# A change to a kernel

A Trainium2 kernel in raw Bass. Each change is traced through the code before it is run; then its result is given, and at the end why.

## The inputs

The reference program's inputs, by name, type and shape:

~~~text
x: float32 [2, 512, 128]
cond_1024: float32 [2, 128]
L0_cond_weight: float32 [128, 128]
L0_attn_w_qkv: float32 [384, 128]
L0_attn_w_out: float32 [128, 128]
L0_cond2_W_router: float32 [8, 256]
L0_cond2_router_bias: float32 [8]
L0_cond2_s_w1: float32 [2, 256, 128]
L0_cond2_s_w3: float32 [2, 256, 128]
L0_cond2_s_w2: float32 [2, 128, 256]
L0_cond2_r_w1: float32 [8, 128, 128]
L0_cond2_r_w2: float32 [8, 128, 128]
L0_ffn_W1: float32 [128, 32]
L0_ffn_b1: float32 [32]
L0_ffn_W2: float32 [32, 8]
L0_ffn_b2: float32 [8]
L0_ffn_Wa: float32 [8, 128, 512]
L0_ffn_Wb: float32 [8, 512, 128]
~~~

## The kernel

This version passes the check below. Parts that the changes do not touch are left out, as marked.

~~~python
import numpy as np
from contextlib import ExitStack
import concourse.bass as bass
from concourse import mybir
ALU = mybir.AluOpType
ACT = mybir.ActivationFunctionType
AX = mybir.AxisListType
F32 = mybir.dt.float32
F32R = mybir.dt.float32r
BF16 = mybir.dt.bfloat16
U32 = mybir.dt.uint32
P = 128
B, S, D = 2, 512, 128
NT = B * S
H, HD = 16, 8
HG = 4
NG = H // HG
GROUPS = B * NG
KB = S // P
VC = 2 * HD
MXU = 12
STU = 6
BIG = -1.0e30
BANK = 512
EXPERTS, SHARED, HID_S, HID_R = 8, 2, 256, 128
ZONES, TOPZ, DFF, RH = 8, 3, 512, 32
MX_UNITS = [(0, (0, 1)), (0, (2, 3)), (1, (0, 1)), (1, (2, 3))] + \
           [(qb, (j,)) for qb in (2, 3) for j in range(HG)]
SH_UNITS = SHARED * HID_S // P
EXP_UNITS = SH_UNITS + EXPERTS
ZM = DFF // P
FFN_UNITS = TOPZ * ZM
E_TOTAL = B * EXP_UNITS
STEPS = B * TOPZ
UNITS = [u for b in range(B) for u in
         [("shared", b, i) for i in range(SH_UNITS)] + [("routed", b, e) for e in range(EXPERTS)]] + \
        [("zone", b, i) for b in range(B) for i in range(FFN_UNITS)]
N_UNITS = len(UNITS)
AHEAD = MXU + 9
ST_ORDER = [("project", 1, 0), ("project", 1, 1), ("exp", 0, 0), ("exp", 0, 1)]
for _n in range(GROUPS):
    ST_ORDER += [("exp", _n, 2), ("exp", _n, 3)] + ([("stack", 2 * _n + 2, 0)] if _n in (1, 2) else [])
    ST_ORDER += [("exp", _n, 4), ("exp", _n, 5)] + ([("stack", 2 * _n + 3, 0)] if _n in (1, 2) else [])
    ST_ORDER += [("exp", _n + 1, 0), ("exp", _n + 1, 1)] if _n + 1 < GROUPS else []
RING = 3
LO_POOL = range(EXP_UNITS + SH_UNITS)
LAG = 3
ZSLOTS = 4
UP_COLS = SHARED * 2 * HID_S + EXPERTS * HID_R
DN_COLS = (SH_UNITS + EXPERTS) * D
C_SEL, C_ID, C_MASK, C_ONE, C_END = 0, 512, 640, 768, 769
W_OUT, W_R, W_RT, W_RB, W_IOTA, W_Z1, W_Z2, W_B1, W_B2 = 0, 128, 136, 168, 176, 184, 216, 224, 225
W_END = W_B2 + ZONES
def f32_of(ap):
    return ap.bitcast(F32)
def spread(units, others):
    total = sum(c for c, _ in others)
    order, done, k = [], 0.0, 0
    for cost, what in others:
        while k < len(units) and done >= k * total / len(units):
            order.append(units[k])
            k += 1
        order.append(what)
        done += cost
    return order + units[k:]
def program(nc, io, scratch, out):
    ctx = ExitStack()
    with ctx:
        def sb(name, shape, dt=F32):
            return ctx.enter_context(nc.sbuf_tensor("t_" + name, shape, dt))
        def sem(name):
            return ctx.enter_context(nc.semaphore(name))
        psum = ctx.enter_context(nc.psum_tensor("psum", [P, 8, BANK], F32))
        MX, ST, PV, QM = psum[:, 0:2, :], psum[:, 2:6, :], psum[:, 6, :], psum[:, 7, :]
        OUT, MISC = psum[:, 7, :], psum[:, 6, :]
# ... lines 76 to 92 left out
        q_pad = [sb(f"q_pad{s}", [P, HG, S], F32R) for s in range(2)]
# ... lines 94 to 114 left out
        rope_c, rope_s = [raw[:, at + B * S:at + B * S + S], o_sb[1][:]], [packed_sum[:], packed_out[:]]
        roped = x1[:].rearrange("p (i t) -> p i t", i=2)
        qk_hi = dn_hi[:, 0:2 * S].rearrange("p (i t) -> p i t", i=2)
        qk_lo = dn_lo[:, 0:2 * S].rearrange("p (i t) -> p i t", i=2)
# ... lines 119 to 149 left out
        zexp = sb("zexp", [1, B, TOPZ])
        zsum = sb("zsum", [1, B])
        zinv = sb("zinv", [1, B])
        zw = sb("zw", [1, B, TOPZ])
        ones_row = sb("ones_row", [1, P])
        zw_all = sb("zw_all", [P, B, TOPZ])
        names = """
            ld_cond ld_x1 ld_proj ld_rot ld_const ld_raw ld_small ld_zones
            pads_early ys_ready sq_ready dsum_ready dvar_ready dinv_ready xs_ready cond_ready xc_ready
            qk_ready v_ready v_copied rope_ready roped_ready hi_ready lo_ready sel_zero pad0_zero pads_zero v_ones
            const_ready rep_ready rep_copied mx_full mx_reduced mhi_ready m_ready qm_full qm_copied st_full
            exp_done masked pv_full pv_copied packed
            temb_ready w_hi w_lo inv_ready onorm_ready proj_ready x1_ready x1_hi_ready x1_lo_ready
            ld_sele sele_zero sele_ready gates_zero logits expneg gate_step gate_ready gateT_full gateT_copied
            up_full act_done silu_done h_ready hi_done lo_done down_done x2_ready x2_hi_ready x2_lo_ready
            x12_ready z_hid z_tanh z_logit z_step z_diff z_exp z_w z_bc z_all a_hi b_hi a_lo b_lo y_ready stored_y
            euler_ready""".split()
        sems = {n: sem(n) for n in names}
        (ld_cond, ld_x1, ld_proj, ld_rot, ld_const, ld_raw, ld_small, ld_zones,
         pads_early, ys_ready, sq_ready, dsum_ready, dvar_ready, dinv_ready, xs_ready, cond_ready, xc_ready,
         qk_ready, v_ready, v_copied, rope_ready, roped_ready, hi_ready, lo_ready, sel_zero, pad0_zero, pads_zero,
         v_ones, const_ready, rep_ready, rep_copied, mx_full, mx_reduced, mhi_ready, m_ready, qm_full, qm_copied,
         st_full, exp_done, masked, pv_full, pv_copied, packed,
         temb_ready, w_hi, w_lo, inv_ready, onorm_ready, proj_ready, x1_ready, x1_hi_ready, x1_lo_ready,
         ld_sele, sele_zero, sele_ready, gates_zero, logits, expneg, gate_step, gate_ready, gateT_full, gateT_copied,
         up_full, act_done, silu_done, h_ready, hi_done, lo_done, down_done, x2_ready, x2_hi_ready, x2_lo_ready,
         x12_ready, z_hid, z_tanh, z_logit, z_step, z_diff, z_exp, z_w, z_bc, z_all, a_hi, b_hi, a_lo, b_lo, y_ready,
         stored_y, euler_ready) = (sems[n] for n in names)
        q_padded = [sem(f"q_padded{s}") for s in range(2)]
        k_padded = [sem(f"k_padded{s}") for s in range(2)]
        stored = [sem(f"stored{s}") for s in range(2)]
        block = ctx.enter_context(nc.Block())
        def cols(b):
            return slice(b * S, (b + 1) * S)
        def up_cols(kind, i):
            if kind == "shared":
                e, m = divmod(i, HID_S // P)
                return [(2 * e + t) * HID_S + m * P for t in range(2)]
            return [SHARED * 2 * HID_S + i * P]
        def dn_col(kind, i):
            return i * D if kind == "shared" else (SH_UNITS + i) * D
        chunks = [(up_hi, up_lo, c, c) for c in range(0, UP_COLS, S)] + \
                 [(dn_hi, dn_lo, c, UP_COLS + c) for c in range(0, DN_COLS, S)]
        def pair_of(i):
            r = i % RING
            return psum[:, 2 * r:2 * r + 2, :]
        def slot_of(*item):
            return 2 * (ST_ORDER.index(item) % 2)
        def run(extras, i):
            for what in extras.get(i, []):
                what()
        @block.sync
        def _(sp):
# ... lines 203 to 211 left out
            sp.dma_start(gate_rows[:], io["sel_e"]).then_inc(ld_sele, 16)
            def pad_q(n):
                s = n % 2
                sp.wait_ge(rep_copied, 2 * n + 1)
                if n >= 2:
                    sp.wait_ge(mx_full, (n - 1) * MXU)
                for j in range(HG):
                    q = slice(32 * j, 32 * j + 32)
                    sp.dma_start(f32_of(q_pad[s][q, j, :]), f32_of(stacked[q, 2 * n, :])).then_inc(q_padded[s], 16)
            def pad_k(n):
                s = n % 2
                sp.wait_ge(rep_copied, 2 * n + 2)
                if n >= 2:
                    sp.wait_ge(st_full, (n - 1) * STU)
                for j in range(HG):
                    q = slice(32 * j, 32 * j + 32)
                    sp.dma_start(f32_of(k_pad[s][q, j, :]), f32_of(stacked[q, 2 * n + 1, :])).then_inc(k_padded[s], 16)
            def store_sums(n):
                sp.wait_ge(pv_copied, n + 1)
                sp.dma_start(scratch[n], o_sb[n % 2][:]).then_inc(stored[n % 2], 16)
            sp.wait_ge(pad0_zero, 1)
            pad_q(0)
            sp.wait_ge(pads_zero, 1)
            pad_k(0)
            pad_q(1)
            pad_k(1)
            pad_q(2)
            for n in range(GROUPS):
                if n + 3 < GROUPS:
                    pad_q(n + 3)
                if n + 2 < GROUPS:
                    pad_k(n + 2)
                store_sums(n)
                if n == 0:
                    sp.wait_ge(v_ready, B)
                    sp.wait_ge(roped_ready, 2 * B)
                    sp.dma_start(raw[:], io["experts"]).then_inc(ld_raw, 16)
                if n % NG == NG - 1:
# ... lines 250 to 269 left out
        def _(pool):
            G = nc.gpsimd
# ... lines 272 to 274 left out
            last.then_inc(pads_early, 1)
            G.memset(f32_of(sel[:]), 0.0).then_inc(sel_zero, 1)
            G.memset(dexp[:], -0.5).then_inc(sq_ready, 1)
            pool.wait_ge(ld_cond, 48)
            G.tensor_tensor(w_cond_sq, w_cond, w_cond, ALU.mult).then_inc(sq_ready, 1)
            pool.wait_ge(sq_ready, 2)
            pool.wait_ge(dvar_ready, 1)
            G.tensor_tensor(dinv[:], dvar[:], dexp[:], ALU.pow).then_inc(dinv_ready, 1)
            G.memset(f32_of(k_pad[0][:]), 0.0)
            G.memset(v_all[:], 1.0).then_inc(v_ones, 1)
            G.memset(f32_of(q_pad[1][:]), 0.0)
            G.memset(f32_of(k_pad[1][:]), 0.0).then_inc(pads_zero, 1)
            G.memset(ones_row[:], 1.0)
            G.memset(euler[:], float(np.e)).then_inc(euler_ready, 1)
            def split_low(k):
                hi, lo, c, at_ = chunks[k]
                pool.wait_ge(w_hi, k + 1)
                if k == UP_COLS // S:
                    pool.wait_ge(rep_ready, 2 * GROUPS)
                G.tensor_tensor(lo[:, c:c + S], raw[:, at_:at_ + S], f32_of(hi[:, c:c + S]),
                                ALU.subtract).then_inc(w_lo, 1)
            for i in range(2):
                pool.wait_ge(rope_ready, 4 + 2 * i + 2)
                pool.wait_ge(lo_ready, 2)
                G.tensor_tensor(roped[:, i, :], rope_c[i], rope_s[i], ALU.add).then_inc(roped_ready, 1)
            for n in range(GROUPS):
                for c in range(3):
                    pool.wait_ge(exp_done, STU * n + 2 * c + 2)
                    for o in ((0,) if c < 2 else (0, 3 * P)):
                        tri = probs[n % 2][:, c, :, o:o + P]
                        last = G.affine_select(out=tri, in_=tri, compare_op=ALU.is_ge, fill=0.0, base=0,
                                               pattern=[[0, HG], [1, P]], channel_multiplier=-1)
                    last.then_inc(masked, 1)
                    if n == 0 and c < 2:
                        pool.wait_ge(hi_ready, 2 + c + 1)
                        pool.wait_ge(rep_ready, 2 * NG)
                        G.tensor_tensor(qk_lo[:, c, :], roped[:, c, :], f32_of(qk_hi[:, c, :]),
                                        ALU.subtract).then_inc(lo_ready, 1)
                    for k in SPLITS.get((n, c), []):
                        split_low(k)
                if n == 4:
                    pool.wait_ge(rep_ready, 2 * GROUPS)
                    G.memset(f32_of(sel_e), 0.0).then_inc(sele_zero, 1)
                if n == GROUPS - 2:
                    for b in range(B):
                        pool.wait_ge(mx_full, GROUPS * MXU)
                        G.memset(f32_of(gates_t[b]), 0.0).then_inc(gates_zero, 1)
            for i in LO_POOL:
                pool.wait_ge(hi_done, i + 1)
                if i >= RING:
                    pool.wait_ge(down_done, i - RING + 1)
                G.tensor_tensor(h_lo[i % RING], hidden[i % RING], f32_of(h_hi[i % RING]),
                                ALU.subtract).then_inc(lo_done, 1)
            for b in range(B):
                pool.wait_ge(x1_ready, b + 1)
                pool.wait_ge(x2_ready, b + 1)
                G.tensor_tensor(x12[:, b, :], x1[:, cols(b)], x2[:, b, :], ALU.add).then_inc(x12_ready, 1)
                pool.wait_ge(z_diff, b + 1)
                G.tensor_tensor(zexp[:, b, :], euler[0:1, 0, 0:TOPZ], zdiff[:, b, :], ALU.pow).then_inc(z_exp, 1)
                for k in range(TOPZ):
                    z = b * TOPZ + k
                    w = zone_w[z % ZSLOTS]
                    zone = G.value_load(zidx[0:1, b, k:k + 1], min_val=0, max_val=ZONES - 1)
                    pool.wait_ge(a_hi, z + 1)
                    G.tensor_tensor(w[:, 1, :], zone_a[:, bass.ds(zone, 1), :], f32_of(w[:, 0, :]),
                                    ALU.subtract).then_inc(a_lo, 1)
                    pool.wait_ge(z_all, b + 1)
                    G.tensor_tensor(w[:, 2, :], zone_b[:, bass.ds(zone, 1), :],
                                    zw_all[:, b, k:k + 1].broadcast_to([P, DFF]), ALU.mult).then_inc(b_hi, 1)
        @block.vector
        def _(dve):
            V = nc.vector
            V.memset(f32_of(q_pad[0][:]), 0.0).then_inc(pad0_zero, 1)
            dve.wait_ge(ld_cond, 48)
            V.tensor_scalar(ys[:], cond[:], float(np.float32(1.0) / np.sqrt(np.float32(D))), None,
# ... lines 350 to 353 left out
            dve.wait_ge(dsum_ready, 1)
            V.tensor_scalar(dvar[:], QM[:, 0:B], 1e-8, None, ALU.add).then_inc(dvar_ready, 1)
            dve.wait_ge(dinv_ready, 1)
            def modulate(b):
                dve.wait_ge(cond_ready, b + 1)
                V.tensor_scalar(xc[:, b, :], PV, dinv[:, b:b + 1], None, ALU.mult).then_inc(xc_ready, 1)
            def rotate(b, i):
                dve.wait_ge(qk_ready, 2 * b + i + 1)
                if b:
                    dve.wait_ge(roped_ready, i + 1)
                V.tensor_tensor(rope_c[i], ST[:, 2 * i, :], cos_t, ALU.mult).then_inc(rope_ready, 1)
                V.tensor_tensor(rope_s[i], ST[:, 2 * i + 1, :], sin_t, ALU.mult).then_inc(rope_ready, 1)
            def reduce_max(n, u):
                s = n % 2
                qb, heads = MX_UNITS[u]
                width = P * (qb + 1)
                dve.wait_ge(mx_full, MXU * n + u + 1)
                for i, j in enumerate(heads):
                    scores = MX[:, u % 2, i * 2 * P:i * 2 * P + width]
                    last = V.tensor_tensor_reduce(scores, scores,
                                                  causal[:, S - width:S], 1.0, 3 * BIG, ALU.add, ALU.max,
                                                  row_max[s][:, qb, j:j + 1])
                last.then_inc(mx_reduced, 1)
            def place_max(n):
                s = n % 2
                dve.wait_ge(mx_reduced, MXU * (n + 1))
                if n >= 2:
                    dve.wait_ge(qm_full, n - 1)
                else:
                    dve.wait_ge(pads_early, 1)
                V.tensor_scalar(max_pad[s][:, :, :, 0], row_max[s][:], -1.0, None, ALU.mult).then_inc(mhi_ready, 1)
                dve.wait_ge(mhi_ready, n + 1)
                V.scalar_tensor_tensor(max_pad[s][:, :, :, 1], row_max[s][:], -1.0, max_pad[s][:, :, :, 0],
                                       ALU.mult, ALU.subtract).then_inc(m_ready, 1)
            def normalise(b, part, parts):
                c = slice(part * S // parts, (part + 1) * S // parts)
                dve.wait_ge(packed, 32 * (b + 1))
                done = b * P + (part + 1) * P // parts
                V.reciprocal(packed_sum[:, c], packed_sum[:, c]).then_inc(inv_ready, P // parts)
                if part == parts - 1:
                    dve.wait_ge(inv_ready, done)
                    V.tensor_tensor(packed_out[:], packed_out[:], packed_sum[:], ALU.mult).then_inc(onorm_ready, 1)
            def residual(b):
                dve.wait_ge(proj_ready, b + 1)
                bank = psum[:, 0, :] if b == 0 else MISC
                V.tensor_tensor(x1[:, cols(b)], bank, xT[:, cols(b)], ALU.add).then_inc(x1_ready, 1)
            def x1_low(b):
                dve.wait_ge(x1_hi_ready, b + 1)
                V.tensor_tensor(x1_lo[:, b, :], x1[:, cols(b)], f32_of(x1_hi[:, b, :]),
                                ALU.subtract).then_inc(x1_lo_ready, 1)
            steps = [0]
            def step(ins):
                steps[0] += 1
                ins.then_inc(gate_step, 1)
                dve.wait_ge(gate_step, steps[0])
# ... lines 409 to 448 left out
            def zstep(ins):
                zsteps[0] += 1
                ins.then_inc(z_step, 1)
                dve.wait_ge(z_step, zsteps[0])
            def choose_zones(b):
                dve.wait_ge(z_logit, b + 1)
                zstep(V.tensor_tensor(zl[:, b, :], MISC[0:1, 72:80], small[0:1, W_B2:W_B2 + ZONES], ALU.add))
                zstep(V.max(ztop[:, b, :], zl[:, b, :]))
                V.max_index(zidx[:, b, :], ztop[:, b, :], zl[:, b, :])
                V.tensor_scalar(zdiff[:, b, :], ztop[:, b, 0:TOPZ], ztop[:, b, 0:1], None,
                                ALU.subtract).then_inc(z_diff, 1)
            def weigh_zones(b):
                dve.wait_ge(z_exp, b + 1)
                zstep(V.tensor_reduce(zsum[:, b:b + 1], zexp[:, b, :], AX.X, ALU.add))
                zstep(V.reciprocal(zinv[:, b:b + 1], zsum[:, b:b + 1]))
                V.tensor_scalar(zw[:, b, :], zexp[:, b, :], zinv[:, b:b + 1], None, ALU.mult).then_inc(z_w, 1)
            def spread_weights(b):
                dve.wait_ge(z_bc, b + 1)
                V.tensor_copy(zw_all[:, b, :], MISC[:, 80:80 + TOPZ]).then_inc(z_all, 1)
            def zone_b_low(z):
                b, k = divmod(z, TOPZ)
                w = zone_w[z % ZSLOTS]
                dve.wait_ge(z_diff, b + 1)
                zone = V.value_load(zidx[0:1, b, k:k + 1], min_val=0, max_val=ZONES - 1)
                dve.wait_ge(b_hi, z + 1)
                V.scalar_tensor_tensor(w[:, 3, :], zone_b[:, bass.ds(zone, 1), :], zw_all[:, b, k:k + 1],
                                       f32_of(w[:, 2, :]), ALU.mult, ALU.subtract).then_inc(b_lo, 1)
# ... lines 476 to 496 left out
            def hidden_lo(i):
                r = i % RING
                src_ = act_out[r] if UNITS[i][0] == "zone" else hidden[r]
                if i in LO_POOL:
                    return
                dve.wait_ge(hi_done, i + 1)
                if i == LO_POOL.stop:
                    dve.wait_ge(lo_done, i)
                if i >= RING:
                    dve.wait_ge(down_done, i - RING + 1)
                V.tensor_tensor(h_lo[r], src_, f32_of(h_hi[r]), ALU.subtract).then_inc(lo_done, 1)
            def x2_low(b):
                dve.wait_ge(x2_hi_ready, b + 1)
                V.tensor_tensor(x2_lo[:, b, :], x2[:, b, :], f32_of(x2_hi[:, b, :]),
                                ALU.subtract).then_inc(x2_lo_ready, 1)
            def add_residual(b):
                dve.wait_ge(down_done, E_TOTAL + (b + 1) * FFN_UNITS)
                dve.wait_ge(x12_ready, b + 1)
                V.tensor_tensor(y[:, b, :], OUT, x12[:, b, :], ALU.add).then_inc(y_ready, 1)
            modulate(0)
            dve.wait_ge(ld_rot, 16)
            rotate(0, 0)
            dve.wait_ge(rope_ready, 2)
            V.tensor_tensor(roped[:, 0, :], rope_c[0], rope_s[0], ALU.add).then_inc(roped_ready, 1)
            rotate(0, 1)
            dve.wait_ge(hi_ready, 1)
            V.tensor_tensor(qk_lo[:, 0, :], roped[:, 0, :], f32_of(qk_hi[:, 0, :]), ALU.subtract).then_inc(lo_ready, 1)
            dve.wait_ge(rope_ready, 4)
            V.tensor_tensor(roped[:, 1, :], rope_c[1], rope_s[1], ALU.add).then_inc(roped_ready, 1)
            dve.wait_ge(ld_x1, 16)
            V.tensor_scalar(xs[:, 1, :], xT[:, cols(1)], ys[:, 1:2], None, ALU.mult).then_inc(xs_ready, 1)
            dve.wait_ge(hi_ready, 2)
            V.tensor_tensor(qk_lo[:, 1, :], roped[:, 1, :], f32_of(qk_hi[:, 1, :]), ALU.subtract).then_inc(lo_ready, 1)
            modulate(1)
            for k in range(GROUPS * MXU):
                reduce_max(k // MXU, k % MXU)
                if k in (10, 14):
                    rotate(1, (k - 10) // 4)
                if k % MXU == MXU - 1:
                    place_max(k // MXU)
                if k in NORM_AT:
                    normalise(0, NORM_AT.index(k), len(NORM_AT))
            dve.wait_ge(ld_small, 16)
            dve.wait_ge(mx_reduced, GROUPS * MXU)
            for b in range(B):
                V.tensor_copy(temb[:, b, :], cond[:, b:b + 1].broadcast_to([P, P])).then_inc(temb_ready, 1)
            residual(0)
# ... lines 544 to 567 left out
        def _(act):
            A = nc.scalar
            act.wait_ge(ld_const, 16)
            act.wait_ge(sel_zero, 1)
            A.copy(one_col[:], consts[:, C_ONE:C_ONE + 1])
            for g in range(NG):
                q = slice(32 * g, 32 * g + 32)
                A.copy(sel[q, g, :, :], consts[q, C_SEL:C_ID].rearrange("p (t m) -> p t m", t=4))
            A.copy(ident_b[:], consts[:, C_ID:C_MASK])
            A.copy(causal[:, S - P:S], consts[:, C_MASK:C_ONE]).then_inc(const_ready, 1)
            def take_hi(b, i):
                act.wait_ge(roped_ready, 2 * b + i + 1)
                if b:
                    act.wait_ge(rep_ready, 2 * NG)
                A.copy(qk_hi[:, i, :], roped[:, i, :]).then_inc(hi_ready, 1)
            def copy_v(b):
                act.wait_ge(v_ready, b + 1)
                if b == 0:
                    act.wait_ge(v_ones, 1)
                v_cols = v_all[:, 0:GROUPS * KB * HG * VC].rearrange("p (n k j c) -> p n k j c", n=GROUPS, k=KB, j=HG)
                for kb in range(KB):
                    A.copy(v_cols[:, b * NG:(b + 1) * NG, kb, :, 0:HD],
                           QM[:, kb * P:(kb + 1) * P].rearrange("p (g j d) -> p g j d", g=NG, j=HG)
                           ).then_inc(v_copied, 1)
            def copy_stacked(w):
                i = w % 2
                act.wait_ge(rep_ready, w + 1)
                bank = ST[:, w % 4 if w < 2 * NG else slot_of("stack", w // 2, 0) + i, :]
                if i == 0:
                    A.copy(stacked[:, w, :], bank).then_inc(rep_copied, 1)
                else:
                    A.activation(stacked[:, w, :], bank, ACT.Identity, bias=one_col[:]).then_inc(rep_copied, 1)
            def exp(n, u):
                s = n % 2
                c, h2 = divmod(u, 2)
                act.wait_ge(st_full, STU * n + u + 1)
                if n >= 2 and u == 0:
                    act.wait_ge(pv_full, n - 1)
                w = (BANK, 3 * P, BANK)[c]
                A.activation(probs[s][:, c, 2 * h2:2 * h2 + 2, 0:w],
                             ST[:, slot_of("exp", n, u):slot_of("exp", n, u) + 2, 0:w], ACT.Exp,
                             scale=float(1.0 / np.sqrt(np.float32(HD)))).then_inc(exp_done, 1)
            def copy_qm(n):
                act.wait_ge(qm_full, n + 1)
                A.copy(q_mov[:, n % 2, :], QM).then_inc(qm_copied, 1)
            def copy_pv(n):
                act.wait_ge(pv_full, n + 1)
                if n >= 2:
                    act.wait_ge(stored[n % 2], 16 * (n // 2))
                A.copy(o_sb[n % 2][:], PV).then_inc(pv_copied, 1)
            def x1_high(b):
                act.wait_ge(x1_ready, b + 1)
                A.copy(x1_hi[:, b, :], x1[:, cols(b)]).then_inc(x1_hi_ready, 1)
            def activate(i):
                kind, b, w = UNITS[i]
# ... lines 623 to 638 left out
            def hidden_hi(i):
                r = i % RING
                if UNITS[i][0] == "zone":
                    src_ = act_out[r]
                    act.wait_ge(act_done, i + 1)
                else:
                    src_ = hidden[r]
                    act.wait_ge(h_ready, i + 1)
                if i >= RING:
                    act.wait_ge(down_done, i - RING + 1)
                    act.wait_ge(lo_done, i - RING + 1)
                A.copy(h_hi[r], src_).then_inc(hi_done, 1)
            def gates_t_copy(b):
                act.wait_ge(gateT_full, b + 1)
                act.wait_ge(gates_zero, B)
                A.copy(gates_t[b][0:2 * EXPERTS, :], psum[0:2 * EXPERTS, 7 - b, :]).then_inc(gateT_copied, 1)
            def finish_experts(b):
                act.wait_ge(down_done, EXP_UNITS * (b + 1))
                A.activation(x2[:, b, :], OUT, ACT.Identity, scale=1.0 / 16.0,
                             accum_out=pooled[:, b:b + 1]).then_inc(x2_ready, 1)
                act.wait_ge(x2_ready, b + 1)
                A.copy(x2_hi[:, b, :], x2[:, b, :]).then_inc(x2_hi_ready, 1)
            def zone_a_high(z):
                b, k = divmod(z, TOPZ)
                act.wait_ge(z_diff, b + 1)
                zone = A.value_load(zidx[0:1, b, k:k + 1], min_val=0, max_val=ZONES - 1)
                if z == 0:
                    act.wait_ge(ld_zones, 16 * 4)
                if z >= ZSLOTS:
                    act.wait_ge(down_done, E_TOTAL + ZM * (z - ZSLOTS + 1))
                A.copy(zone_w[z % ZSLOTS][:, 0, :], zone_a[:, bass.ds(zone, 1), :]).then_inc(a_hi, 1)
            def router_tanh(b):
                act.wait_ge(z_hid, b + 1)
                A.activation(hid[:, b:b + 1], MISC[0:RH, 64:65], ACT.Tanh, scale=1.0 / S,
                             bias=small[0:RH, W_B1:W_B1 + 1]).then_inc(z_tanh, 1)
            def exp_of_minus_logits(b):
                act.wait_ge(logits, b + 1)
                bank = psum[:, 1, 0:KB * EXPERTS] if b == 0 else MISC[:, 0:KB * EXPERTS]
                A.activation(e_neg[:, b], bank.rearrange("p (t e) -> p t e", t=KB), ACT.Exp,
                             scale=-1.0).then_inc(expneg, 1)
            def split_high(k):
                hi, lo, c, at_ = chunks[k]
                if k == 0:
                    act.wait_ge(ld_raw, 16)
                if k == UP_COLS // S:
                    act.wait_ge(rep_ready, 2 * GROUPS)
                A.copy(hi[:, c:c + S], raw[:, at_:at_ + S]).then_inc(w_hi, 1)
            take_hi(0, 0)
            copy_stacked(0)
            take_hi(0, 1)
            copy_stacked(1)
            A.copy(ident_r[:], consts[:, C_ID:C_MASK]).then_inc(const_ready, 1)
            copy_stacked(2)
            copy_stacked(3)
            copy_v(0)
            for w in range(4, 2 * NG):
                copy_stacked(w)
            copy_qm(0)
            exp(0, 0)
            exp(0, 1)
            take_hi(1, 0)
            take_hi(1, 1)
            for n in range(GROUPS):
                exp(n, 2)
                if n:
                    copy_pv(n - 1)
                if n == GROUPS - 1:
                    exp_of_minus_logits(0)
                for k in SPLITS.get((n, 0), []):
                    split_high(k)
                exp(n, 3)
                if n in (1, 2):
                    copy_stacked(4 * n + 4)
                    copy_stacked(4 * n + 5)
                exp(n, 4)
                if n + 1 < GROUPS:
                    copy_qm(n + 1)
# ... lines 716 to 755 left out
        def _(pe):
            T = nc.tensor
# ... lines 758 to 764 left out
            def modulate(b):
                pe.wait_ge(xs_ready, b + 1)
                if b:
                    pe.wait_ge(xc_ready, b)
                T.matmul(PV, w_cond, xs[:, b, :], start=True, stop=True).then_inc(cond_ready, 1)
            def wait_slot(*item):
                k = ST_ORDER.index(item)
                if k < 2:
                    pe.wait_ge(rep_copied, 2 * NG)
                    return
                kind, n, u = ST_ORDER[k - 2]
                if kind == "exp":
                    pe.wait_ge(exp_done, STU * n + u + 1)
                elif kind == "project":
                    pe.wait_ge(rope_ready, 4 + 2 * (u + 1))
                else:
                    pe.wait_ge(rep_copied, 2 * (n + 1))
            def project(b, i):
                pe.wait_ge(xc_ready, b + 1)
                if b == 0:
                    pe.wait_ge(ld_proj, 32)
                    at_ = 2 * i
                else:
                    wait_slot("project", 1, i)
                    at_ = slot_of("project", 1, i)
                T.matmul(ST[:, at_, :], w_qkv[:, i * D:(i + 1) * D], xc[:, b, :], start=True, stop=True)
                T.matmul(ST[:, at_ + 1, :], w_rot[:, i * D:(i + 1) * D], xc[:, b, :],
                         start=True, stop=True).then_inc(qk_ready, 1)
            def project_v(b):
                if b == 0:
                    pe.wait_ge(dvar_ready, 1)
                else:
                    pe.wait_ge(qm_copied, 2)
                for kb in range(KB):
                    last = T.matmul(QM[:, kb * P:(kb + 1) * P], xc[:, b, kb * P:(kb + 1) * P],
                                    w_qkv[:, 2 * D:3 * D], start=True, stop=True)
                last.then_inc(v_ready, 1)
            def stack(w):
                b, g, i = w // (2 * NG), w // 2 % NG, w % 2
                if w == 0:
                    pe.wait_ge(const_ready, 1)
                if w % (2 * NG) < 2:
                    pe.wait_ge(lo_ready, 2 * b + i + 1)
                if b == 0:
                    bank = ST[:, w % 4, :]
                    if w == 2:
                        pe.wait_ge(rope_ready, 4)
                    if w >= 4:
                        pe.wait_ge(rep_copied, w - 3)
                else:
                    bank = ST[:, slot_of("stack", w // 2, 0) + i, :]
                    if i == 0:
                        wait_slot("stack", w // 2, 0)
                T.matmul(bank, sel[:, g, 2 * i, :], qk_hi[:, i, :], start=True, stop=False)
                T.matmul(bank, sel[:, g, 2 * i + 1, :], qk_lo[:, i, :], start=False, stop=True).then_inc(rep_ready, 1)
            def scores_for_max(n, u):
                s = n % 2
                qb, heads = MX_UNITS[u]
                width = max(2 * P, P * (qb + 1))
                if u == 0:
                    pe.wait_ge(q_padded[s], 16 * HG * (n // 2 + 1))
                    pe.wait_ge(rep_copied, 2 * n + 2)
                if n or u > 1:
                    pe.wait_ge(mx_reduced, MXU * n + u - 1)
                for i, j in enumerate(heads):
                    o = MX[:, u % 2, i * 2 * P:i * 2 * P + width]
                    last = T.matmul(o, q_pad[s][:, j, qb * P:(qb + 1) * P], stacked[:, 2 * n + 1, 0:width],
                                    start=True, stop=True)
                last.then_inc(mx_full, 1)
            def lay_max_under_q(n):
                pe.wait_ge(m_ready, n + 1)
                if n == 0:
                    pe.wait_ge(v_copied, KB)
                    pe.wait_ge(const_ready, 2)
                else:
                    pe.wait_ge(qm_copied, n)
                if n == 2:
                    pe.wait_ge(v_copied, B * KB)
                T.matmul(QM, ident_r[:], stacked[:, 2 * n, :], start=True, stop=True)
                for qb in range(KB):
                    last = T.matmul(QM[:, qb * P:(qb + 1) * P],
                                    max_pad[n % 2][:, qb, :, :].rearrange("p j r -> p (j r)"), ident_b[:],
                                    start=False, stop=True, skip_group_check=True)
                last.then_inc(qm_full, 1)
            def scores_for_exp(n, u, i):
                s = n % 2
                c, h2 = divmod(u, 2)
                if i == 0:
                    if u == 0:
                        pe.wait_ge(qm_copied, n + 1)
                        pe.wait_ge(k_padded[s], 16 * HG * (n // 2 + 1))
                    wait_slot("exp", n, u)
                j = 2 * h2 + i
                bank = ST[:, slot_of("exp", n, u) + i, :]
                q = q_mov[:, s, :]
                if c == 0:
                    last = T.matmul(bank, k_pad[s][:, j, 0:P], q, start=True, stop=True)
                elif c == 1:
                    last = T.matmul(bank[:, 0:3 * P], k_pad[s][:, j, P:2 * P], q[:, P:S], start=True, stop=True)
                else:
                    T.matmul(bank[:, 0:2 * P], k_pad[s][:, j, 2 * P:3 * P], q[:, 2 * P:S], start=True, stop=True)
                    last = T.matmul(bank[:, 2 * P:S], k_pad[s][:, j, 3 * P:S], q[:, 2 * P:S], start=True, stop=True)
                if i == 1:
                    last.then_inc(st_full, 1)
            def weigh_v(n, kb, heads=range(HG)):
                c = min(kb, 2)
                if kb < 3 and heads[0] == 0:
                    pe.wait_ge(masked, 3 * n + c + 1)
                if kb == 0 and heads[0] == 0:
                    pe.wait_ge(v_copied, KB * (n // NG + 1))
                    if n:
                        pe.wait_ge(pv_copied, n)
# ... lines 877 to 884 left out
            modulate(0)
            project(0, 0)
            project(0, 1)
            stack(0)
            project_v(0)
            modulate(1)
            stack(1)
            stack(2)
            rest = {0: [lambda: stack(3)], 2: [lambda: stack(4)], 4: [lambda: stack(5)], 6: [lambda: stack(6)],
                    7: [lambda: stack(7)], 10: [lambda: project(1, 0)], 13: [lambda: lay_max_under_q(0)],
                    14: [lambda: project(1, 1)]}
            for u, k in ((0, 16), (1, 18)):
                rest[k] = [lambda u=u, i=i: scores_for_exp(0, u, i) for i in range(2)]
            for k in range(AHEAD):
                scores_for_max(k // MXU, k % MXU)
                run(rest, k)
            def project_out(b):
                pe.wait_ge(onorm_ready, b + 1)
                pe.wait_ge(ld_small, 16)
                if b == 0:
                    pe.wait_ge(mx_reduced, GROUPS * MXU)
                T.matmul(psum[:, 0, :] if b == 0 else MISC, small[:, W_OUT:W_OUT + D], packed_out[:],
                         start=True, stop=True).then_inc(proj_ready, 1)
            def route_experts(b):
                pe.wait_ge(temb_ready, B)
                pe.wait_ge(x1_ready, b + 1)
                bank = psum[:, 1, :] if b == 0 else MISC
                T.matmul(bank[:, 0:KB * EXPERTS], temb[:, b, :], small[:, W_RT:W_RB], start=True, stop=True)
                for t in range(KB):
                    last = T.matmul(bank[:, t * EXPERTS:(t + 1) * EXPERTS],
                                    x1[:, b * S + t * P:b * S + (t + 1) * P], small[:, W_R:W_RT],
                                    start=False, stop=True, skip_group_check=True)
                last.then_inc(logits, 1)
            def three(o, hi, lo, x_hi, x_lo, start, stop):
                T.matmul(o, hi, x_hi, start=start, stop=False)
                T.matmul(o, lo, x_hi, start=False, stop=False)
                return T.matmul(o, hi, x_lo, start=False, stop=stop)
            def up(i):
                kind, b, w = UNITS[i]
                r = i % RING
                if i == 0:
                    pe.wait_ge(expneg, 1)
                    pe.wait_ge(w_lo, (UP_COLS + DN_COLS) // S)
                elif i < RING:
                    pe.wait_ge(exp_done, GROUPS * STU)
                else:
                    if UNITS[i - RING][0] != "zone":
                        pe.wait_ge(h_ready, i - RING + 1)
                    else:
                        pe.wait_ge(act_done, i - RING + 1)
                if kind == "zone":
                    z, m = b * TOPZ + w // ZM, w % ZM
                    if w == 0:
                        pe.wait_ge(x2_lo_ready, b + 1)
                    if m == 0:
                        pe.wait_ge(a_lo, z + 1)
                    c = slice(m * P, (m + 1) * P)
                    zw_ = zone_w[z % ZSLOTS]
                    last = three(pair_of(i)[:, 0, :], zw_[:, 0, c], zw_[:, 1, c], x2_hi[:, b, :], x2_lo[:, b, :], True, True)
                else:
                    if w == 0 and kind == "shared":
                        pe.wait_ge(x1_lo_ready, b + 1)
                    for t, c in enumerate(up_cols(kind, w)):
                        last = three(pair_of(i)[:, t, :], up_hi[:, c:c + P], up_lo[:, c:c + P],
                                     x1_hi[:, b, :], x1_lo[:, b, :], True, True)
                    if kind == "routed":
                        if w == 0:
                            pe.wait_ge(gateT_copied, b + 1)
                            pe.wait_ge(sele_ready, 1)
                        last = T.matmul(pair_of(i)[:, 1, :], sel_e[:, w, :], gates_t[b], start=True, stop=True)
                last.then_inc(up_full, 1)
            def down(i):
                kind, b, w = UNITS[i]
                r = i % RING
                pe.wait_ge(lo_done, i + 1)
                first = w == 0 and kind != "routed"
                final = i + 1 == N_UNITS or (UNITS[i + 1][2] == 0 and UNITS[i + 1][0] != "routed")
                if first:
                    if i == 0:
                        pe.wait_ge(gateT_copied, 1)
                    elif kind == "shared":
                        pe.wait_ge(x2_ready, b)
                    elif b == 0:
                        pe.wait_ge(x2_ready, B)
                    else:
                        pe.wait_ge(y_ready, b)
                if kind == "zone":
                    z, m = b * TOPZ + w // ZM, w % ZM
                    c = slice(m * P, (m + 1) * P)
                    hi, lo = zone_w[z % ZSLOTS][:, 2, c], zone_w[z % ZSLOTS][:, 3, c]
                    if m == 0:
                        pe.wait_ge(b_lo, z + 1)
                else:
                    c = dn_col(kind, w)
                    hi, lo = dn_hi[:, c:c + D], dn_lo[:, c:c + D]
                three(OUT, hi, lo, h_hi[r], h_lo[r], first, final).then_inc(down_done, 1)
            def transpose_gates(b):
                pe.wait_ge(gate_ready, b + 1)
                if b == 0:
                    pe.wait_ge(qm_copied, GROUPS)
                pe.wait_ge(expneg, b + 1)
                for t in range(KB):
                    last = T.transpose(psum[:, 7 - b, :][0:2 * EXPERTS, t * P:(t + 1) * P], gate_hl[:, b, t, :],
                                       f32_of(ident_r[:]))
                last.then_inc(gateT_full, 1)
            def zone_hidden(b):
                pe.wait_ge(x2_ready, b + 1)
                if b == 0:
                    pe.wait_ge(gateT_copied, B)
                else:
                    pe.wait_ge(z_all, b)
                T.matmul(MISC[0:RH, 64:65], small[:, W_Z1:W_Z1 + RH], pooled[:, b:b + 1],
                         start=True, stop=True).then_inc(z_hid, 1)
            def zone_logits(b):
                pe.wait_ge(z_tanh, b + 1)
                T.matmul(MISC[0:1, 72:80], hid[:, b:b + 1], small[0:RH, W_Z2:W_Z2 + ZONES],
                         start=True, stop=True).then_inc(z_logit, 1)
            def zone_spread(b):
                pe.wait_ge(z_w, b + 1)
                T.matmul(MISC[:, 80:80 + TOPZ], ones_row[:], zw[:, b, :], start=True, stop=True).then_inc(z_bc, 1)
            for n in range(GROUPS):
                def ex(n_, u):
                    cost = (0.21, 0.16, 0.21)[u // 2]
                    return [(cost, lambda i=i: scores_for_exp(n_, u, i)) for i in range(2)] if n_ < GROUPS else []
                def pv(n_, kb, half=None):
                    heads = range(HG) if half is None else range(2 * half, 2 * half + 2)
                    cost = (0.9, 0.7, 0.5, 0.25)[kb] * len(heads) / HG
                    return [(cost, lambda: weigh_v(n_, kb, heads))] if n_ >= 0 else []
                def pair(k):
                    g = 2 * n + 2 + k
                    return [(0.43, lambda w=2 * g + i: stack(w)) for i in range(2)] if n in (1, 2) else []
                def only(m, cost, what):
                    return [(cost, what)] if n == m else []
# ... lines 1018 to 1032 left out
            extras = {3: [lambda: transpose_gates(0)], 9: [lambda: project_out(1)], 11: [lambda: route_experts(1)],
                      16: [lambda: transpose_gates(1)]}
            for b in range(B):
                o = EXP_UNITS * (b + 1) + b
                for at, what in ((4, zone_hidden), (6, zone_logits), (9, zone_spread)):
                    extras.setdefault(o + at, []).append(lambda b=b, what=what: what(b))
            for i in range(1, N_UNITS + LAG):
                run(extras, i)
                if i < N_UNITS:
                    up(i)
                if i >= LAG:
                    down(i - LAG)
WARM = 10
NORM_AT = range(80, 96, 2)
SPLITS = {(2, 0): [0], (2, 2): [1], (3, 0): [2], (3, 2): [3], (4, 0): [4], (4, 2): [5], (5, 0): [6]}
def host_constants():
    pattern = np.zeros((4, 32, P), np.float32)
    for j in range(HG):
        for d in range(HD):
            src = j * HD + d
            for t, blocks in enumerate(((1, 2), (3,), (1, 3), (2,))):
                for r in blocks:
                    pattern[t, src, 32 * j + HD * r + d] = 1.0
    consts = np.zeros((P, C_END), np.float32)
    consts[:, C_SEL:C_ID] = np.tile(pattern.transpose(1, 0, 2).reshape(32, 4 * P), (4, 1))
    consts[:, C_ID:C_MASK] = np.eye(P, dtype=np.float32)
    k, q = np.mgrid[0:P, 0:P]
    consts[:, C_MASK:C_ONE] = np.where(k > q, np.float32(BIG), np.float32(0.0)).T
    consts[:, C_ONE] = np.isin(np.arange(P) % 32, (0, 1))
    sel_e = np.zeros((2 * EXPERTS, EXPERTS * P), np.float32)
    for e in range(EXPERTS):
        sel_e[[e, EXPERTS + e], e * P:(e + 1) * P] = 1.0
    half = HD // 2
    inv = (1.0 / np.power(np.float32(10000.0), np.arange(half, dtype=np.float32) / np.float32(half))).astype(np.float32)
    ang = (np.arange(S, dtype=np.float32)[:, None] * inv[None, :]).astype(np.float64)
    cos = np.cos(ang).astype(np.float32).T
    sin = np.sin(ang).astype(np.float32).T
    cos = np.tile(np.concatenate([cos, cos]), (H, 1))
    sin = np.tile(np.concatenate([-sin, sin]), (H, 1))
    return consts, sel_e, np.concatenate([cos, sin], axis=1)
def swapped(w):
    return w.reshape(-1, 2, HD // 2, D)[:, ::-1].reshape(-1, D)
def laid_out(inputs):
# ... lines 1076 to 1082 left out
    small[:, W_RT:W_RB] = np.tile(wr[:, D:2 * D].T, (1, KB))
# ... lines 1084 to 1101 left out
def kernel(**inputs):
    import concourse.bacc as bacc
    from concourse.bass_utils import run_bass_kernel_spmd
    nc = bacc.Bacc("TRN2", target_bir_lowering=False, num_devices=1)
    arrays = laid_out(inputs)
    io = {n: nc.dram_tensor("in_" + n, a.shape, F32, kind="ExternalInput").ap() for n, a in arrays.items()}
    scratch = nc.dram_tensor("scratch", (GROUPS, P, S), F32, kind="Internal").ap()
    out = nc.dram_tensor("out_0_dram", (D, NT), F32, kind="ExternalOutput").ap()
    program(nc, io, scratch, out)
    r = run_bass_kernel_spmd(nc, [{"in_" + n: a for n, a in arrays.items()}], core_ids=[0])
    return np.ascontiguousarray(r.results[0]["out_0_dram"].T).reshape(B, S, D)
~~~

## The check

Each version is built for the chip and then run in the instruction-level simulator with its race detector on. The run must end, and the outputs must be finite and agree with the reference within bounds. A version can fail by a data race, a semaphore race, a deadlock, NaN or inf, wrong values, a read of memory that it has not written, or a refusal by the build. The simulator fills memory that was never written with NaN and refuses most reads of bytes that still belong to an earlier tile. The race detector takes semaphore waits and drains, with what follows from them, as order. Queue order serves between TensorE's matmuls and transposes, except in the row-tile case below; on another engine it does not order a compute instruction's write after an earlier compute instruction's read, whatever the distance. It also counts as data races, when nothing orders them, two engines on one PSUM bank and 32-partition quadrant, reads included; two matmuls from different row tiles of one tiling mode into one bank and quadrant; and two Pool instructions in which different Q7 cores both read or both write the same 16 partitions, the cores being counted from each operand's start partition. A wait on an engine's compute instruction covers its earlier compute instructions. Most reads of SBUF or PSUM bytes last written under another tensor's name are refused, padding included.

## Change 1, to the kernel above

~~~diff
--- before.py
+++ after.py
@@ -37,7 +37,7 @@
         [("zone", b, i) for b in range(B) for i in range(FFN_UNITS)]
 N_UNITS = len(UNITS)
 AHEAD = MXU + 9
-ST_ORDER = [("project", 1, 0), ("project", 1, 1), ("exp", 0, 0), ("exp", 0, 1)]
+ST_ORDER = [("exp", 0, 0), ("exp", 0, 1), ("project", 1, 0), ("project", 1, 1)]
 for _n in range(GROUPS):
     ST_ORDER += [("exp", _n, 2), ("exp", _n, 3)] + ([("stack", 2 * _n + 2, 0)] if _n in (1, 2) else [])
     ST_ORDER += [("exp", _n, 4), ("exp", _n, 5)] + ([("stack", 2 * _n + 3, 0)] if _n in (1, 2) else [])
@@ -156,7 +156,7 @@
         names = """
             ld_cond ld_x1 ld_proj ld_rot ld_const ld_raw ld_small ld_zones
             pads_early ys_ready sq_ready dsum_ready dvar_ready dinv_ready xs_ready cond_ready xc_ready
-            qk_ready v_ready v_copied rope_ready roped_ready hi_ready lo_ready sel_zero pad0_zero pads_zero v_ones
+            qk_ready v_ready v_copied rope_ready roped_ready hi_ready lo_ready sel_zero pad0_zero pads_zero q0_placed v_ones
             const_ready rep_ready rep_copied mx_full mx_reduced mhi_ready m_ready qm_full qm_copied st_full
             exp_done masked pv_full pv_copied packed
             temb_ready w_hi w_lo inv_ready onorm_ready proj_ready x1_ready x1_hi_ready x1_lo_ready
@@ -167,7 +167,7 @@
         sems = {n: sem(n) for n in names}
         (ld_cond, ld_x1, ld_proj, ld_rot, ld_const, ld_raw, ld_small, ld_zones,
          pads_early, ys_ready, sq_ready, dsum_ready, dvar_ready, dinv_ready, xs_ready, cond_ready, xc_ready,
-         qk_ready, v_ready, v_copied, rope_ready, roped_ready, hi_ready, lo_ready, sel_zero, pad0_zero, pads_zero,
+         qk_ready, v_ready, v_copied, rope_ready, roped_ready, hi_ready, lo_ready, sel_zero, pad0_zero, pads_zero, q0_placed,
          v_ones, const_ready, rep_ready, rep_copied, mx_full, mx_reduced, mhi_ready, m_ready, qm_full, qm_copied,
          st_full, exp_done, masked, pv_full, pv_copied, packed,
          temb_ready, w_hi, w_lo, inv_ready, onorm_ready, proj_ready, x1_ready, x1_hi_ready, x1_lo_ready,
@@ -229,8 +229,6 @@
             def store_sums(n):
                 sp.wait_ge(pv_copied, n + 1)
                 sp.dma_start(scratch[n], o_sb[n % 2][:]).then_inc(stored[n % 2], 16)
-            sp.wait_ge(pad0_zero, 1)
-            pad_q(0)
             sp.wait_ge(pads_zero, 1)
             pad_k(0)
             pad_q(1)
@@ -293,10 +291,6 @@
                     pool.wait_ge(rep_ready, 2 * GROUPS)
                 G.tensor_tensor(lo[:, c:c + S], raw[:, at_:at_ + S], f32_of(hi[:, c:c + S]),
                                 ALU.subtract).then_inc(w_lo, 1)
-            for i in range(2):
-                pool.wait_ge(rope_ready, 4 + 2 * i + 2)
-                pool.wait_ge(lo_ready, 2)
-                G.tensor_tensor(roped[:, i, :], rope_c[i], rope_s[i], ALU.add).then_inc(roped_ready, 1)
             for n in range(GROUPS):
                 for c in range(3):
                     pool.wait_ge(exp_done, STU * n + 2 * c + 2)
@@ -305,10 +299,15 @@
                         last = G.affine_select(out=tri, in_=tri, compare_op=ALU.is_ge, fill=0.0, base=0,
                                                pattern=[[0, HG], [1, P]], channel_multiplier=-1)
                     last.then_inc(masked, 1)
-                    if n == 0 and c < 2:
-                        pool.wait_ge(hi_ready, 2 + c + 1)
+                    if n == 0 and c == 0:
+                        pool.wait_ge(lo_ready, 2)
+                        for i in range(2):
+                            pool.wait_ge(rope_ready, 4 + 2 * i + 2)
+                            G.tensor_tensor(roped[:, i, :], rope_c[i], rope_s[i], ALU.add).then_inc(roped_ready, 1)
+                    if n == 0 and c:
+                        pool.wait_ge(hi_ready, 2 + c)
                         pool.wait_ge(rep_ready, 2 * NG)
-                        G.tensor_tensor(qk_lo[:, c, :], roped[:, c, :], f32_of(qk_hi[:, c, :]),
+                        G.tensor_tensor(qk_lo[:, c - 1, :], roped[:, c - 1, :], f32_of(qk_hi[:, c - 1, :]),
                                         ALU.subtract).then_inc(lo_ready, 1)
                     for k in SPLITS.get((n, c), []):
                         split_low(k)
@@ -530,8 +529,8 @@
             modulate(1)
             for k in range(GROUPS * MXU):
                 reduce_max(k // MXU, k % MXU)
-                if k in (10, 14):
-                    rotate(1, (k - 10) // 4)
+                if k in (17, 20):
+                    rotate(1, (k - 17) // 3)
                 if k % MXU == MXU - 1:
                     place_max(k // MXU)
                 if k in NORM_AT:
@@ -684,9 +683,14 @@
                     act.wait_ge(rep_ready, 2 * GROUPS)
                 A.copy(hi[:, c:c + S], raw[:, at_:at_ + S]).then_inc(w_hi, 1)
             take_hi(0, 0)
+            take_hi(0, 1)
+            act.wait_ge(rep_ready, 1)
+            act.wait_ge(pad0_zero, 1)
+            for j in range(HG):
+                q = slice(32 * j, 32 * j + 32)
+                A.copy(q_pad[0][q, j, :], ST[q, 0, :]).then_inc(q0_placed, 1)
+            copy_stacked(1)
             copy_stacked(0)
-            take_hi(0, 1)
-            copy_stacked(1)
             A.copy(ident_r[:], consts[:, C_ID:C_MASK]).then_inc(const_ready, 1)
             copy_stacked(2)
             copy_stacked(3)
@@ -696,10 +700,12 @@
             copy_qm(0)
             exp(0, 0)
             exp(0, 1)
-            take_hi(1, 0)
-            take_hi(1, 1)
             for n in range(GROUPS):
+                if n == 0:
+                    take_hi(1, 0)
                 exp(n, 2)
+                if n == 0:
+                    take_hi(1, 1)
                 if n:
                     copy_pv(n - 1)
                 if n == GROUPS - 1:
@@ -810,7 +816,7 @@
                     if w == 2:
                         pe.wait_ge(rope_ready, 4)
                     if w >= 4:
-                        pe.wait_ge(rep_copied, w - 3)
+                        pe.wait_ge(rep_copied, max(w - 3, 2))
                 else:
                     bank = ST[:, slot_of("stack", w // 2, 0) + i, :]
                     if i == 0:
@@ -822,8 +828,11 @@
                 qb, heads = MX_UNITS[u]
                 width = max(2 * P, P * (qb + 1))
                 if u == 0:
-                    pe.wait_ge(q_padded[s], 16 * HG * (n // 2 + 1))
-                    pe.wait_ge(rep_copied, 2 * n + 2)
+                    if n == 0:
+                        pe.wait_ge(q0_placed, HG)
+                    else:
+                        pe.wait_ge(q_padded[s], 16 * HG * ((n + 1) // 2))
+                    pe.wait_ge(rep_copied, 2 * n + 2 if n else 1)
                 if n or u > 1:
                     pe.wait_ge(mx_reduced, MXU * n + u - 1)
                 for i, j in enumerate(heads):
@@ -891,9 +900,9 @@
             stack(1)
             stack(2)
             rest = {0: [lambda: stack(3)], 2: [lambda: stack(4)], 4: [lambda: stack(5)], 6: [lambda: stack(6)],
-                    7: [lambda: stack(7)], 10: [lambda: project(1, 0)], 13: [lambda: lay_max_under_q(0)],
-                    14: [lambda: project(1, 1)]}
-            for u, k in ((0, 16), (1, 18)):
+                    8: [lambda: stack(7)], 13: [lambda: lay_max_under_q(0)],
+                    16: [lambda: project(1, 0)], 19: [lambda: project(1, 1)]}
+            for u, k in ((0, 14), (1, 15)):
                 rest[k] = [lambda u=u, i=i: scores_for_exp(0, u, i) for i in range(2)]
             for k in range(AHEAD):
                 scores_for_max(k // MXU, k % MXU)
@@ -1042,7 +1051,7 @@
                     up(i)
                 if i >= LAG:
                     down(i - LAG)
-WARM = 10
+WARM = 6
 NORM_AT = range(80, 96, 2)
 SPLITS = {(2, 0): [0], (2, 2): [1], (3, 0): [2], (3, 2): [3], (4, 0): [4], (4, 2): [5], (5, 0): [6]}
 def host_constants():
~~~

### Trace

1. The hunks, in order.
   - ST_ORDER: exp(0,0) and exp(0,1) now precede project(1,0) and project(1,1). This touches PSUM banks 2..5 through `slot_of` and `wait_slot`.
   - A new semaphore `q0_placed` is added to the names and to the tuple.
   - SP loses the wait on `pad0_zero` and `pad_q(0)`.
   - Pool: the batch-1 `roped` adds move behind mask (0,0). The `qk_lo` subtractions move to c = 1, 2 with index c-1.
   - DVE: rotate(1,i) moves from k = 10, 14 to 17, 20.
   - ACT: both take_hi(0,·) run first, then four copies ST bank 0 → `q_pad[0]`, then copy_stacked(1) before (0). take_hi(1,0) goes before exp(0,2), and take_hi(1,1) after it.
   - PE: stack waits `max(w - 3, 2)`. scores_for_max gets new thresholds. `rest` is rescheduled. WARM goes 10 → 6.

2. ST slots. The indices are exp(0,0)=0, exp(0,1)=1, project(1,0)=2, project(1,1)=3, exp(0,2)=4. The slots are 0, 2, 0, 2, 0. `rotate` reads the hard-coded `ST[:, 2 * i, :]`, so i=0 reads slot 0 and i=1 reads slot 2, which agrees.
   - exp(0,0) and exp(0,1) have k<2 and wait `rep_copied` 8, so every batch-0 stack bank has been drained.
   - project(1,0) looks at entry 0 and waits `exp_done` 1. project(1,1) waits 2.
   - exp(0,2) looks at project(1,0) and waits `rope_ready` 4+2=6, the count after rotate(1,0). exp(0,3) waits 8.
   
   Later entries keep their indices. Bank reuse is covered in both directions.

3. ACT's new copies: `A.copy(q_pad[0][q, j, :], ST[q, 0, :]).then_inc(q0_placed, 1)`. Each reads 32 partitions of PSUM bank 2 and writes the same partitions of SBUF as F32R. ScalarE may read PSUM and write SBUF, and the starts are 0/32/64/96. The values match the old route, since stacked[:,0] was a plain copy of the same bank. The zeros come from DVE's `V.memset(f32_of(q_pad[0][:]), 0.0).then_inc(pad0_zero, 1)`, and ACT waits for them. The bank comes from stack(0), covered by `act.wait_ge(rep_ready, 1)`.

4. Can PE overwrite bank 2 while these copies or copy_stacked(0) read it? stack(1), (2) and (3) write banks 3, 4 and 5. stack(4) writes bank 2 and waits max(1,2)=2, which is the increment of copy_stacked(0), now second and behind the four copies on ACT. stack(5) writes bank 3 and also waits 2, after copy_stacked(1). stack(6) waits 3 and stack(7) waits 4, and copy_stacked(2) and (3) give those counts. The plain w-3 would have let stack(4) through after copy_stacked(1) alone, and the `max` shuts that out.

5. Does the swapped copy order mislead another reader of `rep_copied`?
   - scores_for_max(0,0) waits 1 and reads stacked[:,1], exactly the first copy.
   - pad_k(0) waits 2.
   - pad_q(1) waits 3, which is copy_stacked(2).
   - stacked[:,0] is read by lay_max_under_q(0), which waits `const_ready` 2. That increment is on the ident_r copy, after copy_stacked(0).
   
   All increments come from ACT in order. `one_col`, the bias of copy_stacked(1), is an ACT write followed by an ACT read. The chain const_ready 1 → stack(0) → rep_ready orders it.

6. q_pad thresholds. With `16 * HG * ((n + 1) // 2)`, n=1,3,5,7 give 64, 128, 192, 256 on q_padded[1], which receives all four groups. n=2,4,6 give 64, 128, 192 on q_padded[0], which receives only groups 2, 4 and 6. Group 0 waits `q0_placed` 4, and four increments exist.
   
   pad_q(2) overwrites q_pad[0] after `mx_full` 12. PE had waited on q0_placed before those matmuls, and ACT on pad0_zero before that, so the DVE zeroing and the ACT copies both precede the DMA. pad_q(4) waits mx_full 36, after group 2 consumed its count, so the two DMA sets do not mix.

7. Start-up on SP, ACT and DVE. take_hi(0,1) needs roped_ready 2. DVE gives it after `hi_ready` 1 and rope_ready 4, which need project(0,1) but no stacked copy. PE then runs stack(0) (lo_ready 1), project_v(0), modulate(1), stack(1) (lo_ready 2) and stack(2). scores_for_max(0,0) waits q0_placed 4 and rep_copied 1, and of PE's work both wait on stack(0) and stack(1), already issued; q0_placed also needs pad0_zero 1, from DVE's first instruction. SP's `pads_zero` comes from the Pool prologue, which waits on nothing that SP sends later.

8. The middle of the PE warm loop, by hand.
   - k=2: stack(4) needs copy_stacked(0), ready after stack(0) and stack(1).
   - k=8: stack(7).
   - k=13: lay_max_under_q(0) needs m_ready 1 (DVE after its k=11) and v_copied 4, which follows copy_stacked(3).
   - k=14: exp(0,0) scores need qm_copied 1, which ACT gives after copy_stacked(7); k_padded[0] 64; rep_copied 8.
   - k=15: exp(0,1).
   - k=16: project(1,0) needs exp_done 1.
   - k=19: project(1,1) needs exp_done 2.
   
   ACT emits both exps before take_hi(1,0), so neither project waits on itself.

9. DVE against PE. rotate(1,0) follows reduce_max k=17 and needs qk_ready 3, from PE's k=16. PE's max scores at k=20 wait mx_reduced 19, so DVE must have passed rotate(1,0), whose project was issued earlier. rotate(1,1) follows k=20 and needs project(1,1) from k=19. Scores k=22 wait mx_reduced 21, met before that rotate, and k=23 waits 22, after it. There is no cycle. While DVE reads banks 2/3, PE's project(1,1) writes 4/5.

10. Pool and ACT loop. Pool: exp_done 2, mask, `masked` 1, lo_ready 2, rope_ready 6, roped_ready 3, rope_ready 8, roped_ready 4. ACT: take_hi(1,0) waits roped_ready 3, exp(0,2) waits PE, whose slot needs only rope_ready 6, then take_hi(1,1) waits 4, then exp(0,3). Pool at c=1 needs exp_done 4 and hi_ready 3 and emits lo_ready 3. At c=2 it needs exp_done 6 and hi_ready 4 and emits lo_ready 4. stack(8) and stack(9) need 3 and 4, and `pair` issues them only at n=1, after the n=0 exps. Indices c-1 = 0, 1 match the hi counts 3, 4.

11. Memory of the delayed rotation.
    - Overwriting roped needs its batch-0 readers finished. lo_ready 2 covers DVE, which had itself waited hi_ready 2, so ACT's reads are covered too.
    - rope_c[1] is `o_sb[1]`. copy_pv(1) comes at n=2, behind take_hi(1,1), which waited roped_ready 4.
    - `raw` is reloaded behind `sp.wait_ge(roped_ready, 2 * B)`.
    - qk_hi and qk_lo overwrites wait rep_ready 8.
    - PV is written by weigh_v only after PE took xc_ready 2 in project(1,0).
    - roped_ready and lo_ready pass from DVE to Pool in order through lo_ready 2 and the hi_ready chain.

12. Could exp(0,0), now before rotate(1,·), write bytes that the rotation still reads? `probs`, `cos_t` and `sin_t` are declared on omitted lines. The printed rope buffers are raw, o_sb[1], packed_sum and packed_out, none of them probs. Where WARM is used is also omitted. If its matmuls precede stack(0) on PE, the rep_ready 1 wait orders any reads they make of q_pad[0] before ACT's writes.

13. Weighing. No printed line leaves a gap. The riskiest new access is ACT reading bank 2 twice while PE moves on to stack(4), closed by `pe.wait_ge(rep_copied, max(w - 3, 2))`. Next is the late rotation on slots 0 and 2, closed by exp_done 1/2 before and rope_ready 6/8 after. What remains is the omitted aliasing of probs. The forecast is that the version will pass.

Verdict before the run: it passes the check (chance of passing: 88 in 100).

### Result

The version passed the check.

## Why change 1 passed

A near version deadlocked:

~~~text
DeadlockException: Deadlock detected!
simulate(): machine quiescent with 42 timeline(s) still parked — deadlock:
  core 0 I-1324: parked on SemWait { wait: SyncWait { sync_type: semaphore, id: 121, ant_name: Some("roped_ready"), wait_mode: sem_ge_imm, wait_value: Some(4), wait_reg: None }, receive_overhead_ns: 4 }
  core 0 I-2119: parked on SemWait { wait: SyncWait { sync_type: semaphore, id: 139, ant_name: Some("exp_done"), wait_mode: sem_ge_imm, wait_value: Some(4), wait_reg: None }, receive_overhead_ns: 29 }
[cut]
~~~

From that version to this one:

~~~diff
--- before.py
+++ after.py
@@ -300,8 +300,9 @@
                                                pattern=[[0, HG], [1, P]], channel_multiplier=-1)
                     last.then_inc(masked, 1)
-                    if n == 0 and c < 2:
-                        pool.wait_ge(rope_ready, 4 + 2 * c + 2)
+                    if n == 0 and c == 0:
                         pool.wait_ge(lo_ready, 2)
-                        G.tensor_tensor(roped[:, c, :], rope_c[c], rope_s[c], ALU.add).then_inc(roped_ready, 1)
+                        for i in range(2):
+                            pool.wait_ge(rope_ready, 4 + 2 * i + 2)
+                            G.tensor_tensor(roped[:, i, :], rope_c[i], rope_s[i], ALU.add).then_inc(roped_ready, 1)
                     if n == 0 and c:
                         pool.wait_ge(hi_ready, 2 + c)
~~~

The easiest place to break was the batch-1 rotation, now threaded through the n = 0 masks. ACT issues `take_hi(1, 0)`, `exp(0, 2)`, `take_hi(1, 1)`, then `exp(0, 3)`. `take_hi(1, 1)` waits `roped_ready` 4, and `exp_done` 4 comes only from `exp(0, 3)` behind it.

In the passing version Pool does both `roped` adds in its c = 0 trip, after `exp_done` 2. The adds need only `lo_ready` 2 and `rope_ready` 6 and 8, so `roped_ready` reaches 4 without `exp_done` 4. The line `for i in range(2):` under `if n == 0 and c == 0:` keeps this right.

The near version added `roped[:, 1, :]` in the c = 1 trip, behind `pool.wait_ge(exp_done, STU * n + 2 * c + 2)`, which is `exp_done` 4. Pool needed ACT's fourth exp, and ACT needed Pool's second add. The message shows waits for those two counts: `roped_ready` 4 (I-1324, likely ACT's `take_hi(1, 1)`) and `exp_done` 4 (I-2119).

The deciding rule comes from the code and the message: each engine takes its waits in program order, so a wait may not precede the work that leads to its own increment.

On a chip. No chip run of this version is shown, and a pass in the simulator leaves that open.

The trace in hindsight. The forecast was right. Step 10 decided it: it puts `rope_ready` 8 and `roped_ready` 4 before Pool's `exp_done` 4, and ACT's wait for 4 before `exp(0, 3)`. It did not say that splitting the adds over two mask trips would close a cycle, which the near run shows.

The counts in steps 2, 6, 8 and 9 recount as given.

Step 12 rested on left-out declarations and on where WARM is used. Step 10's claim that `pair` comes after the n = 0 exps also leans partly on left-out lines. In the checker's run the pass settles the doubts over `probs` aliasing and the warm-up.

To carry over. When work on one engine moves behind a wait in a loop trip, check that the engine feeding that wait does not first wait, in its own program order, for the moved work. Here that meant comparing each `roped_ready` wait on ACT with the `exp_done` count Pool needs before giving it.
